# A change to a kernel

A Trainium2 kernel in raw Bass. Each change is traced through the code before it is run; then its result is given, and at the end why.

## The inputs

The reference program's inputs, by name, type and shape:

~~~text
x: float32 [4, 512, 512]
ctx_1024: float32 [4, 512, 256]
L0_attn_Wqkv_w: float32 [4096, 512]
L0_attn_Wqkv_b: float32 [4096]
L0_attn_lambda_q1: float32 [128]
L0_attn_lambda_k1: float32 [128]
L0_attn_lambda_q2: float32 [128]
L0_attn_lambda_k2: float32 [128]
L0_attn_subln_w: float32 [256]
L0_attn_out_w: float32 [512, 2048]
L0_attn_out_b: float32 [512]
L0_xattn_in_proj_w: float32 [512, 256]
L0_xattn_conv_w: float32 [512, 1, 4]
L0_xattn_conv_b: float32 [512]
L0_xattn_x_proj_w: float32 [48, 512]
L0_xattn_dt_proj_w: float32 [512, 16]
L0_xattn_dt_proj_b: float32 [512]
L0_xattn_A_log: float32 [512, 16]
L0_xattn_D: float32 [512]
L0_ffn_sw1: float32 [256, 512]
L0_ffn_swg: float32 [256, 512]
L0_ffn_sw2: float32 [512, 256]
L0_ffn_rw1: float32 [16, 256, 128]
L0_ffn_rwg: float32 [16, 256, 128]
L0_ffn_rw2: float32 [16, 128, 256]
L0_ffn_Wg: float32 [16, 512]
L0_ffn_Wdown: float32 [128, 512]
L0_ffn_Wup: float32 [512, 128]
L0_ffn_biases: float32 [16]
~~~

## The kernel

This version passes the check below. Parts that the changes do not touch are left out, as marked.

~~~python
import math
from contextlib import ExitStack
import concourse.bass as bass
from concourse import mybir
F32 = mybir.dt.float32
F32R = mybir.dt.float32r
BF16 = mybir.dt.bfloat16
ALU = mybir.AluOpType
ACT = mybir.ActivationFunctionType
AX = mybir.AxisListType
P = 128
B, T, HID = 4, 512, 512
KT = HID // P
TT = T // P
G = 4
HD = 128
# ... lines 17 to 20 left out
SCALE = HD ** -0.5
EPS = 1e-5
NEG = -1e30
CT = 4
NS = 16
RANK = 16
TAPS = 4
CTX = 256
NE = 16
LAT = 128
TOPK = 8
ROUTE_SCALE = 2.5
ATANH = (2.0000000078777487, 0.6666631593508026, 0.40024853723499904,
         0.27961418834331303, 0.2817465726538725)
WGT = 0
# ... lines 36 to 38 left out
WDN = SW2 + 2 * HID
WUP = WDN + KT * LAT
RW = WUP + HID
WCOLS = RW + NE * 768
def rsqrt_newton(dve, step, y, v, tmp):
    step(dve.scalar_tensor_tensor(tmp, y, -0.5, y, ALU.mult, ALU.mult))
    step(dve.tensor_tensor(tmp, tmp, v, ALU.mult))
    step(dve.scalar_tensor_tensor(y, tmp, 1.5, y, ALU.add, ALU.mult))
def chained(engine, sem):
    count = [0]
    def step(ins):
        count[0] += 1
        ins.then_inc(sem, 1)
        engine.wait_ge(sem, count[0])
    return step
def clear(nc, sems):
    nums = [s.num for s in sems]
    assert nums == list(range(nums[0], nums[0] + len(nums)))
    nc.vector.sem_clear(range(nums[0], nums[-1] + 1))
    nc.all_engine_barrier(sem_only=True)
def setup(nc, d, s):
    with ExitStack() as ctx:
        def sb(name, shape, dt=F32):
            return ctx.enter_context(nc.sbuf_tensor(name, shape, dt))
# ... lines 63 to 66 left out
        alog = sb("alog", [P, CT * NS])
        sems = [ctx.enter_context(nc.semaphore(n)) for n in
                ("loaded", "cleared", "const_done", "lam_step", "act_step")]
        loaded, cleared, const_done, lam_step, act_step = sems
        with nc.Block() as block:
            @block.sync
            def _(sp):
                for n in range(4):
                    sp.dma_start(lams[:, n, :], d["lam"][n:n + 1, :].broadcast_to([P, P])).then_inc(loaded, 16)
                sp.dma_start(alog[:, :], d["alog"]).then_inc(loaded, 16)
                sp.dma_start(s["Dcol"][:, :], d["Dcol"]).then_inc(loaded, 16)
            @block.gpsimd
            def _(pool):
                nc.gpsimd.memset(s["ident"][:, :], 0.0).then_inc(cleared, 1)
                nc.gpsimd.memset(s["identb"][:, :], 0.0).then_inc(cleared, 1)
                nc.gpsimd.memset(s["maskb"][:, :], 0.0).then_inc(cleared, 1)
                pool.wait_ge(cleared, 3)
                for m in ("ident", "identb"):
                    nc.gpsimd.affine_select(out=s[m][:, :], in_=s[m][:, :], compare_op=ALU.not_equal, fill=1.0,
                                            base=0, pattern=[[-1, P]], channel_multiplier=1).then_inc(const_done, 1)
                nc.gpsimd.affine_select(out=s["maskb"][:, :], in_=s["maskb"][:, :], compare_op=ALU.is_ge, fill=NEG,
                                        base=0, pattern=[[-1, P]], channel_multiplier=1).then_inc(const_done, 1)
                nc.gpsimd.memset(s["ones"][:, :], 1.0).then_inc(const_done, 1)
                nc.gpsimd.memset(s["two"][:, :], 2.0).then_inc(const_done, 1)
                pool.wait_ge(const_done, 5)
            @block.vector
            def _(dve):
                step = chained(dve, lam_step)
                dve.wait_ge(loaded, 96)
                for n in range(2):
                    step(nc.vector.tensor_tensor(prod[:, n, :], lams[:, 2 * n, :], lams[:, 2 * n + 1, :], ALU.mult))
                step(nc.vector.reduce_sum(lsum[:, :], prod[:, :, :], AX.X))
                dve.wait_ge(act_step, 2)
                step(nc.vector.tensor_tensor(s["neglam"][:, :], lexp[:, 1:2], lexp[:, 0:1], ALU.subtract))
                step(nc.vector.tensor_scalar(s["neglam"][:, :], s["neglam"][:, :], -LAMBDA_INIT, None, ALU.add))
                step(nc.vector.tensor_scalar(s["negA"][:, :], s["negA"][:, :], -1.0, None, ALU.mult))
            @block.scalar
            def _(act):
                act.wait_ge(loaded, 96)
                nc.scalar.activation(s["negA"][:, :], alog[:, :], ACT.Exp).then_inc(act_step, 1)
                act.wait_ge(lam_step, 3)
                nc.scalar.activation(lexp[:, :], lsum[:, :], ACT.Exp).then_inc(act_step, 1)
def scan_inputs(nc, d, s):
    with ExitStack() as ctx:
        def sb(name, shape, dt=F32):
            return ctx.enter_context(nc.sbuf_tensor(name, shape, dt))
        win = sb("win", [P, 2, CT * P])
# ... lines 114 to 368 stand in the diff
NM = 4 * IT
NPROJ = 8 * IT
AHEAD = 7
TILE_COL = (QC, QC + HD, 0, HD, 2 * HD, 3 * HD, QC + KC, QC + KC + HD)
NPIECE = B * CT * NS
NSTATE = B * NS
NDRIVE = 2 * NSTATE
NB = 2
NSTAGE = 12
def split_pairs(g):
    table = {}
    for c in range(8):
        at = 8 * (4 * g - 1) + (c - 5 if c < 6 else c - 4)
# ... lines 382 to 387 left out
def attend_and_scan(nc, d, s):
    with ExitStack() as ctx:
        def sb(name, shape, dt=F32):
            return ctx.enter_context(nc.sbuf_tensor(name, shape, dt))
        def pair(name, shape):
            return sb(name + "_hi", shape, F32R), sb(name + "_lo", shape, F32R)
        def ps(name, shape):
            return ctx.enter_context(nc.psum_tensor(name, shape, F32))
        w = pair("w", [P, KT, GC])
        ow = pair("ow", [P, 4, HID])
        stage = sb("w_stage", [P, 2, KT * HD])
        bias = sb("qk_bias", [P, G, 6])
# ... lines 400 to 411 left out
        acc = sb("acc_sb", [P, 2, HID])
# ... lines 413 to 423 left out
        dtu = sb("dtu_sb", [P, CT, T])
# ... lines 425 to 431 left out
        psO = ps("psO", [P, HID])
        dA = ps("dA", [P, T])
        names = ("bias_loaded", "bias_scaled", "subln_scaled", "one_done", "stage_loaded0", "stage_loaded1",
                 "stage_hi", "stage_lo", "vb_loaded", "vb_hi", "vb_lo", "xa_loaded", "xb_loaded",
                 "proj_done", "proj_hi", "proj_lo", "scores_done", "max_done", "exp_done", "comb_step", "probs_done",
                 "pt_done", "pt_hi", "pt_lo", "pv_done", "sq_done", "var_done", "var_step", "ln_done", "guess_done",
# ... lines 438 to 442 left out
        sems = [ctx.enter_context(nc.semaphore(n)) for n in names]
        S = dict(zip(names, sems))
# ... lines 445 to 452 left out
        def half(buf, h):
            return buf[:, 2 * h:2 * h + 2, :].rearrange("p c t -> p (c t)")
        with nc.Block() as block:
            @block.sync
            def _(sp):
                def load_stage(n):
                    g, c = divmod(n, NSTAGE)
                    buf = stage[:, n % 2, :]
# ... lines 461 to 495 left out
                def store_acc(m):
                    sp.wait_ge(S["acc_done"], m + 1)
                    sp.dma_start(acc_rows("acc", m), acc[:, m % 2, :]).then_inc(S[f"acc_stored{m % 2}"], 16)
                def store_y(b, h):
                    sp.wait_ge(S["piece_done"], 2 * NS * (b + 1) - 1 + h)
                    sp.dma_start(d["y"][b][:, 2 * h * T:2 * (h + 1) * T], half(y, h)).then_inc(S["y_stored"], 16)
# ... lines 502 to 508 left out
                sp.dma_start(bias[:, :, :], d["qk_bias"].rearrange("g p n -> p g n")).then_inc(S["bias_loaded"], 16)
# ... lines 510 to 527 left out
                for p in range(NM + 2):
# ... lines 529 to 545 left out
                    if r == 1 and 0 < b < B:
                        sp.wait_ge(S["y_stored"], 32 * b)
# ... lines 548 to 551 left out
                    if r == NS - 1 and b + 1 < B:
                        sp.wait_ge(S["dbu_done"], 2 * NS * (b + 1))
# ... lines 554 to 568 left out
                    if r == NS - 2 and b + 1 < B:
                        sp.wait_ge(S["dbu_done"], 2 * NS * (b + 1) - 1)
# ... lines 571 to 574 left out
                    if r == 0 and 0 < b < B:
                        sp.wait_ge(S["y_stored"], 32 * b - 16)
# ... lines 577 to 581 left out
                sp.wait_ge(S["y_stored"], 32 * B)
            @block.tensor
            def _(pe):
                def project(r):
# ... lines 586 to 593 left out
                    if c < 2:
                        for m in range(2):
                            for k in range(KT):
                                mm = three(psP[:, m * CTX:(m + 1) * CTX], w, x,
                                           lambda a: a[:, k, TILE_COL[m]:TILE_COL[m] + HD],
                                           lambda a: a[:, k, c * CTX:(c + 1) * CTX], k == 0, k == KT - 1)
                    elif c < 6:
                        c0 = TILE_COL[c]
                        for k in range(KT):
                            mm = three(psP[:, :], w, x, lambda a: a[:, k, c0:c0 + HD], lambda a: a[:, k, :],
                                       k == 0, k == KT - 1)
                    else:
                        if c == 6 and j == 0:
                            pe.wait_ge(S["vb_lo"], g + 1)
                        for t in range(2):
# ... lines 609 to 614 left out
                            mm = nc.tensor.matmul(out, one[:, :], vb[1][:, :], start=False, stop=True)
                    mm.then_inc(S["proj_done"], 1)
                def scores(u):
# ... lines 618 to 624 left out
                    for m in range(2):
                        three(psS[:, u % 2, m, 0:wd], qT, kT, lambda a: a[:, it % 2, 2 * h + m, qt * P:wd],
                              lambda a: a[:, it % 2, m, 0:wd], True, False)
                        mm = nc.tensor.matmul(psS[:, u % 2, m, qt * P:wd], s["identb"][:, :], s["maskb"][:, :],
                                              start=False, stop=True)
                    mm.then_inc(S["scores_done"], 1)
                def turn_probs(u):
                    pe.wait_ge(S["probs_done"], u + 1)
                    for kt in range(width(u) // P):
                        mm = nc.tensor.transpose(psS[:, u % 2, 0, kt * P:(kt + 1) * P],
                                                 prob[:, u % 2, kt * P:(kt + 1) * P], s["ident"][:, :])
                    mm.then_inc(S["pt_done"], 1)
                def values(m):
# ... lines 638 to 643 left out
                    for h in range(2):
                        pe.wait_ge(S["pt_lo"], 2 * m + h + 1)
                        for kt in range(nk):
                            mm = three(psPV[:, h, :], pT, v, lambda a: a[:, h, kt, :],
                                       lambda a: a[:, it % 2, kt, :], kt == 0, kt == nk - 1)
                    mm.then_inc(S["pv_done"], 1)
                def turn_heads(m):
# ... lines 651 to 653 left out
                    for r in range(4):
                        mm = nc.tensor.transpose(psO[:, r * P:(r + 1) * P],
                                                 head[:, r // 2, (r % 2) * P:(r % 2 + 1) * P], s["ident"][:, :])
                    mm.then_inc(S["ot_done"], 1)
                def project_out(m):
# ... lines 659 to 661 left out
                    for r in range(4):
                        mm = three(psO[:, :], hT, ow, lambda a: a[:, r, :], lambda a: a[:, r, :], r == 0, r == 3)
# ... lines 664 to 753 left out
                def guess(m):
                    act.wait_ge(S["var_done"], 2 * m + 2)
                    nc.scalar.activation(rms[:, m % 2, :], var[:, m % 2, :], ACT.Ln, scale=2.0) \
                        .then_inc(S["ln_done"], 1)
                    act.wait_ge(S["ln_done"], m + 1)
                    nc.scalar.activation(rms[:, m % 2, :], rms[:, m % 2, :], ACT.Exp, scale=-0.5) \
                        .then_inc(S["guess_done"], 1)
# ... lines 761 to 985 left out
                def drive(k):
                    state, h = divmod(k, 2)
                    b, r = divmod(state, NS)
                    pool.wait_ge(S[f"b_loaded{state % NB}"], 16 * (state // NB + 1))
                    if r == 0:
                        pool.wait_ge(S[f"dtu_loaded{h}"], 16 * (b + 1))
                    if k >= 4:
                        pool.wait_ge(S["piece_done"], k - 3)
                    nc.gpsimd.tensor_tensor(st[:, k % 4], dtu[:, 2 * h:2 * h + 2, :],
                                            Bn[:, state % NB, :].unsqueeze(1).broadcast_to([P, 2, T]),
                                            ALU.mult).then_inc(S["dbu_done"], 1)
# ... lines 997 to 1038 left out
UNITS = [("s", 0, t) for t in range(2)] + [("e", e, t) for e in range(NE) for t in range(2)]
# ... lines 1040 to 1050 left out
def expert_phase(nc, d, s):
    with ExitStack() as ctx:
        def sb(name, shape, dt=F32):
            return ctx.enter_context(nc.sbuf_tensor(name, shape, dt))
# ... lines 1055 to 1061 left out
        X = [sb(f"x{n}", [P, TT, HID]) for n in range(2)]
# ... lines 1063 to 1097 left out
        S = {n: ctx.enter_context(nc.semaphore(n)) for n in names}
# ... lines 1099 to 1164 left out
        def guess(act, b, i):
            act.wait_ge(S["var_done"], 2 * b + i)
            nc.scalar.activation(rstd[:, :], var[:, :], ACT.Ln).then_inc(S["ln_done"], 1)
            act.wait_ge(S["ln_done"], 2 * b + i)
            nc.scalar.activation(rstd[:, :], rstd[:, :], ACT.Exp, scale=-0.5).then_inc(S["guess_done"], 1)
# ... lines 1170 to 1261 left out
        with nc.Block() as block:
# ... lines 1263 to 1299 left out
            def _(pe):
                def up(b, n):
                    kind, e, t = UNITS[n]
                    N = NU * b + n
# ... lines 1304 to 1324 left out
                def down(b, n):
                    _, e, t = UNITS[n]
                    N = NU * b + n
# ... lines 1328 to 1333 left out
                def shared(b, t):
                    N = NU * b
# ... lines 1336 to 1346 left out
                def turn_weights(b):
                    pe.wait_ge(S["route_done"], b + 1)
                    for t in range(TT):
                        mm = nc.tensor.transpose(psM[0:NE, t * P:(t + 1) * P], sel[:, t, :], s["ident"][:, :])
                    mm.then_inc(S["wT_ps"], 1)
                def latent(b):
                    wait_gbank(pe, "xl", b, 0)
                    for k in range(KT):
                        mm = three(gbank("xl", b, 0), cw, x2T, lambda a: a[:, WDN + k * LAT:WDN + (k + 1) * LAT],
# ... lines 1356 to 1359 left out
                for t in range(TT):
                    pe.wait_ge(S["x2_done"], t + 1)
                    for k in range(KT):
                        mm = nc.tensor.transpose(psU[:, k, t * P:(t + 1) * P], X[0][:, t, k * P:(k + 1) * P],
# ... lines 1364 to 1398 left out
            def _(act):
                def relu_square(b, n):
                    N = NU * b + n
# ... lines 1402 to 1408 left out
                    nc.scalar.activation(act_[:, N % 3, :], act_[:, N % 3, :], ACT.Square).then_inc(S["square_done"], 1)
                def high(b, n):
                    N = NU * b + n
# ... lines 1412 to 1418 left out
                    nc.scalar.copy(hid[0][:, N % 3, :], psU[:, N % 4, :]).then_inc(S["hid_hi"], 1)
                def lat_high(b):
# ... lines 1421 to 1423 left out
                    nc.scalar.copy(lat[0], psA[:, :]).then_inc(S["lat_hi"], 1)
                def last_guess(b):
                    act.wait_ge(S["last_var"], b + 1)
                    nc.scalar.activation(rstd[:, :], var[:, :], ACT.Ln).then_inc(S["last_ln"], 1)
                    act.wait_ge(S["last_ln"], b + 1)
                    nc.scalar.activation(rstd[:, :], rstd[:, :], ACT.Exp, scale=-0.5).then_inc(S["last_guess"], 1)
# ... lines 1430 to 1449 left out
                for b in range(B):
                    for n in range(NU):
                        if n == 0 and b > 0:
                            high(b - 1, NU - 1)
                        if n == 1:
                            high(b, 0)
                            act.wait_ge(S["xl_done"], b + 1)
                            nc.scalar.copy(xl[0][:, :], gbank("xl", b, 0)).then_inc(S["xl_hi"], 1)
# ... lines 1458 to 1465 left out
                        if n == 0:
                            act.wait_ge(S["wT_ps"], b + 1)
                            nc.scalar.copy(wT, psM[0:NE, :]).then_inc(S["wT_sb"], 1)
# ... lines 1469 to 1484 left out
            def _(pool):
                pool.wait_ge(S["rows_loaded"], 32)
                for n in range(TT):
                    prepare_pool(pool, 0, "x0", 0, n)
                chunk_low(pool, 0)
                for n in range(CT):
                    prepare_pool(pool, 0, "yx", 0, n)
                for n in range(1, EARLY):
                    chunk_low(pool, n)
                for b in range(B):
                    for n in range(NU):
                        _, e, t = UNITS[n]
                        if n >= 2:
                            E = NE * b + e
                            N = NU * b + n
                            pool.wait_ge(S["square_done"], N + 1)
                            pool.wait_ge(S[f"wb_loaded{E % 3}"], 16 * (E // 3 + 1))
                            nc.gpsimd.tensor_tensor(act_[:, N % 3, :], act_[:, N % 3, :], wb[:, E % 3, :], ALU.mult) \
                                .then_inc(S["weighted"], 1)
                        if b == 0:
                            for m in SPLIT_AT.get(n, ()):
                                chunk_low(pool, m)
                        for piece in PREPARE.get(n, ()) if b + 1 < B else ():
                            prepare_pool(pool, b + 1, *piece)
            @block.vector
            def _(dve):
# ... lines 1511 to 1530 left out
                def low(b, n):
                    N = NU * b + n
                    dve.wait_ge(S["hid_hi"], N + 1)
                    nc.vector.tensor_tensor(hid[1][:, N % 3, :], psU[:, N % 4, :], f32(hid[0][:, N % 3, :]),
                                            ALU.subtract).then_inc(S["hid_lo"], 1)
                def prod(b, n):
                    N = NU * b + n
                    dve.wait_ge(S["up_done"], N + 1)
                    if n < 2:
                        dve.wait_ge(S["square_done"], N + 1)
# ... lines 1541 to 1548 left out
                def lat_low(b):
                    dve.wait_ge(S["lat_hi"], b + 1)
                    nc.vector.tensor_tensor(lat[1], psA[:, :], f32(lat[0]), ALU.subtract).then_inc(S["lat_lo"], 1)
                def add_out(b, t):
# ... lines 1553 to 1558 left out
                    if t == TT - 1:
                        nc.vector.tensor_scalar(var[:, :], mv[:, :, 1], EPS, None, ALU.add).then_inc(S["last_var"], 1)
                def last_norm(b, t):
# ... lines 1562 to 1565 left out
                    nc.vector.tensor_scalar(x[:, t, :], x[:, t, :], mv[:, t, 0:1], rstd[:, t:t + 1],
                                            ALU.subtract, ALU.mult).then_inc(S["out_done"], 1)
# ... lines 1568 to 1604 left out
def layer(nc, d):
    with ExitStack() as ctx:
        def sb(name, shape, dt=F32):
            return ctx.enter_context(nc.sbuf_tensor(name, shape, dt))
        s = {
            "ident": sb("ident", [P, P]), "identb": sb("identb", [P, P], BF16), "maskb": sb("maskb", [P, P], BF16),
            "ones": sb("ones", [1, P]), "neglam": sb("neglam", [P, 1]), "negA": sb("negA", [P, CT * NS]),
            "Dcol": sb("Dcol", [P, CT]), "two": sb("two", [P, 1]),
# ... lines 1613 to 1617 left out
def lay_out(inputs):
# ... lines 1619 to 1634 left out
    scan_cols = np.concatenate([rows(i["L0_xattn_conv_w"].reshape(CT * P, TAPS), CT),
# ... lines 1636 to 1642 left out
    cw = np.concatenate([flat(i["L0_ffn_Wg"].T, KT), flat(i["L0_ffn_sw1"].T, KT), flat(i["L0_ffn_swg"].T, KT), flat(i["L0_ffn_sw2"].T, 2),
                         flat(i["L0_ffn_Wdown"].T, KT), i["L0_ffn_Wup"].T,
                         routed], axis=1)
    return {
        "x": x.reshape(B * T, HID),
        "xT": x.transpose(0, 2, 1).reshape(B, KT, P, T),
        "w": np.stack(ws), "qk_bias": np.stack(qkb), "v_bias": np.stack(vb),
        "ow": np.stack([rows(ow[g * 512:(g + 1) * 512], 4).reshape(P, -1) for g in range(G)]),
        "subln": i["L0_attn_subln_w"].reshape(2, P).T,
        "lam": lam, "out_b": i["L0_attn_out_b"][None, :],
        "ctxT": i["ctx_1024"].transpose(0, 2, 1).reshape(B, 2, P, T),
        "inT": i["L0_xattn_in_proj_w"].T, "xpT": i["L0_xattn_x_proj_w"].T, "dtT": i["L0_xattn_dt_proj_w"].T,
        "scan_cols": scan_cols,
# ... lines 1656 to 1662 stand in the diff
    import concourse.bacc as bacc
    from concourse.bass_utils import run_bass_kernel_spmd as run
    nc = bacc.Bacc("TRN2", target_bir_lowering=False, num_devices=1)
    arrays, d = {}, {}
    for name, a in lay_out(inputs).items():
        a = np.ascontiguousarray(a)
        arrays[f"in_{name}"] = a
        d[name] = nc.dram_tensor(f"in_{name}", a.shape, mybir.dt.from_np(a.dtype), kind="ExternalInput").ap()
    for name, shape in SCRATCH.items():
        d[name] = nc.dram_tensor(f"scratch_{name}", shape, F32, kind="Internal").ap()
    d["out"] = nc.dram_tensor("out", (B * T, HID), F32, kind="ExternalOutput").ap()
    layer(nc, d)
    r = run(nc, [arrays], core_ids=[0])
    return r.results[0]["out"].reshape(B, T, HID)
~~~

## The check

Each version is built for the chip and then run in the instruction-level simulator with its race detector on. The run must end, and the outputs must be finite and agree with the reference within bounds. A version can fail by a data race, a semaphore race, a deadlock, NaN or inf, wrong values, a read of memory that it has not written, or a refusal by the build. The simulator fills memory that was never written with NaN and refuses most reads of bytes that still belong to an earlier tile. The race detector takes semaphore waits and drains, with what follows from them, as order. Queue order serves between TensorE's matmuls and transposes, except in the row-tile case below; on another engine it does not order a compute instruction's write after an earlier compute instruction's read, whatever the distance. It also counts as data races, when nothing orders them, two engines on one PSUM bank and 32-partition quadrant, reads included; two matmuls from different row tiles of one tiling mode into one bank and quadrant; and two Pool instructions in which different Q7 cores both read or both write the same 16 partitions, the cores being counted from each operand's start partition. A wait on an engine's compute instruction covers its earlier compute instructions. Most reads of SBUF or PSUM bytes last written under another tensor's name are refused, padding included.

## Change 1, to the kernel above

~~~diff
--- before.py
+++ after.py
@@ -114,255 +114,285 @@
         wxp = sb("wxp", [P, CT, RANK + 2 * NS])
         wdt = sb("wdt", [RANK, CT * P])
         cols = sb("scan_cols", [P, CT, TAPS + 2])
-        ctxT = sb("ctxT", [P, 2, T])
+        ctxT = sb("ctxT", [P, 2, 2, T])
         xpad = sb("xpad", [P, CT, TAPS - 1 + T])
-        conv = sb("conv", [P, CT, T])
         th = sb("tanh", [P, CT, T])
-        u = sb("u", [P, CT, T])
+        u = sb("u", [P, 2, CT, T])
         xdbl = sb("xdbl", [RANK + 2 * NS, T])
-        ub = sb("u_back", [P, CT, T])
         v = sb("v", [P, CT, T])
         e = sb("e", [P, CT, T])
         z = sb("z", [P, CT, T])
         z2 = sb("z2", [P, CT, T])
-        q = sb("q", [P, CT, T])
+        dt = sb("dt", [P, CT, T])
+        dtu = sb("dtu", [P, CT, T])
         ud = sb("u_skip", [P, CT, T])
         xraw = sb("x_raw", [P, KT * T])
         xhi = sb("x_split_hi", [P, KT * T], F32R)
         xlo = sb("x_split_lo", [P, KT * T], F32R)
         psX = ctx.enter_context(nc.psum_tensor("psX", [P, CT, T], F32))
-        psV = ctx.enter_context(nc.psum_tensor("psV", [P, 2, T], F32))
-        psD = ctx.enter_context(nc.psum_tensor("psD", [RANK + 2 * NS, T], F32))
-        w_loaded = ctx.enter_context(nc.semaphore("w_loaded"))
-        pad_zero = ctx.enter_context(nc.semaphore("pad_zero"))
-        halved = ctx.enter_context(nc.semaphore("halved"))
-        names = ("ctx_loaded", "ub_loaded", "inproj_done", "pad_done", "conv_step", "tanh_done", "u_done",
-                 "xdbl_ps", "xdbl_sb", "dt_ps", "v_done", "act_step", "guess_done", "recip_step", "recip_done",
-                 "z_done", "square_step", "square_done", "poly_step", "dt_done", "dtu_done", "dtu_last", "stored",
-                 "raw_loaded", "x_hi", "x_lo", "ud_done")
+        psV = ctx.enter_context(nc.psum_tensor("psV", [P, CT, T], F32))
+        psD = psX[0:RANK + 2 * NS, CT - 1, :]
+        names = ("in_loaded", "cols_loaded", "xp_loaded", "dt_loaded", "ctx_loaded0", "ctx_loaded1", "raw_loaded",
+                 "pad_zero", "halved", "inproj_done", "pad_done", "conv_step", "tanh_done", "u_done", "xdbl_ps",
+                 "xdbl_sb", "dt_ps", "v_done", "act_step", "guess_done", "recip_step", "recip_done", "z_done",
+                 "square_step", "square_done", "poly_step", "dt_done", "dtu_done", "dtu_last", "x_hi", "x_lo", "ud_done",
+                 "bc_stored", "xs_stored", "y_stored", "dt_stored0", "dt_stored1", "dtu_stored0", "dtu_stored1")
         sems = [ctx.enter_context(nc.semaphore(n)) for n in names]
         S = dict(zip(names, sems))
-        def load_ctx(sp, b, sem):
-            sp.dma_start(ctxT[:, :, :], d["ctxT"][bass.ds(b, 1), :, :, :].rearrange("b k p t -> p (b k) t")) \
-                .then_inc(sem, 16)
-        def load_raw(sp, b, sem):
-            sp.dma_start(xraw[:, :].rearrange("p (k t) -> p k t", k=KT),
-                         d["xT"][bass.ds(b, 1), :, :, :].rearrange("b k p t -> p (b k) t")).then_inc(sem, 16)
+        CH = KT * T // 2
+        def half(buf, h):
+            return buf[:, 2 * h:2 * h + 2, :]
         with nc.Block() as block:
             @block.sync
             def _(sp):
-                sp.dma_start(win[:, :, :], d["inT"].rearrange("(k p) n -> p k n", p=P)).then_inc(w_loaded, 16)
-                sp.dma_start(wxp[:, :, :], d["xpT"].rearrange("(k p) n -> p k n", p=P)).then_inc(w_loaded, 16)
-                sp.dma_start(wdt[:, :], d["dtT"]).then_inc(w_loaded, 16)
-                sp.dma_start(cols[:, :, :], d["scan_cols"]).then_inc(w_loaded, 16)
-                load_ctx(sp, 0, w_loaded)
-                load_raw(sp, 0, w_loaded)
-                sp.wait_ge(w_loaded, 96)
-            @block.gpsimd
-            def _(pool):
-                nc.gpsimd.memset(xpad[:, :, 0:TAPS - 1], 0.0).then_inc(pad_zero, 1)
-                pool.wait_ge(pad_zero, 1)
-            @block.vector
-            def _(dve):
-                dve.wait_ge(w_loaded, 96)
-                nc.vector.tensor_scalar(cols[:, :, 0:TAPS + 1], cols[:, :, 0:TAPS + 1], 0.5, None, ALU.mult) \
-                    .then_inc(halved, 1)
-        CH = KT * T // 2
-        def stages(front, back):
-            def half(buf, h):
-                return buf[:, 2 * h:2 * h + 2, :]
-            with nc.Block(no_gpsimd_drain=True) as block:
-                @block.sync
-                def _(sp):
-                    def store(name, b, h, buf):
-                        sp.dma_start(d[name][bass.ds(b, 1), :, 2 * h * T:2 * (h + 1) * T].rearrange("b p n -> p (b n)"),
-                                     half(buf, h).rearrange("p c t -> p (c t)")).then_inc(S["stored"], 16)
-                    if back is not None:
-                        sp.dma_start(ub[:, :, :].rearrange("p c t -> p (c t)"),
-                                     d["u"][bass.ds(back, 1), :, :].rearrange("b p n -> p (b n)")) \
-                            .then_inc(S["ub_loaded"], 16)
-                    if front is not None:
-                        sp.wait_ge(S["inproj_done"], CT)
-                        load_ctx(sp, (front + 1) & (B - 1), S["ctx_loaded"])
-                    if back is not None:
-                        sp.wait_ge(S["dt_done"], 1)
-                        store("dt", back, 0, q)
-                        sp.wait_ge(S["dtu_done"], 1)
-                        store("dtu", back, 0, z)
-                    if front is not None:
+                def load_ctx(b):
+                    sp.dma_start(ctxT[:, b % 2, :, :], d["ctxT"][b].rearrange("k p t -> p k t")) \
+                        .then_inc(S[f"ctx_loaded{b % 2}"], 16)
+                def load_raw(b):
+                    sp.dma_start(xraw[:, :].rearrange("p (k t) -> p k t", k=KT), d["xT"][b].rearrange("k p t -> p k t")) \
+                        .then_inc(S["raw_loaded"], 16)
+                def store(name, b, h, buf, sem):
+                    sp.dma_start(d[name][b][:, 2 * h * T:2 * (h + 1) * T], half(buf, h).rearrange("p c t -> p (c t)")) \
+                        .then_inc(S[sem], 16)
+                sp.dma_start(win[:, :, :], d["inT"].rearrange("(k p) n -> p k n", p=P)).then_inc(S["in_loaded"], 16)
+                load_ctx(0)
+                sp.dma_start(cols[:, :, :], d["scan_cols"]).then_inc(S["cols_loaded"], 16)
+                sp.dma_start(wxp[:, :, :], d["xpT"].rearrange("(k p) n -> p k n", p=P)).then_inc(S["xp_loaded"], 16)
+                sp.dma_start(wdt[:, :], d["dtT"]).then_inc(S["dt_loaded"], 16)
+                load_raw(0)
+                load_ctx(1)
+                for p in range(B + 1):
+                    if p > 0:
+                        sp.wait_ge(S["xdbl_sb"], p)
+                        sp.dma_start(d["bc"][p - 1], xdbl[RANK:, :]).then_inc(S["bc_stored"], 16)
+                    if p + 2 < B:
+                        sp.wait_ge(S["inproj_done"], CT * (p + 1))
+                        load_ctx(p + 2)
+                    if p < B:
+                        sp.wait_ge(S["x_lo"], 2 * (p + 1))
+                        for n, buf in enumerate((xhi, xlo)):
+                            sp.dma_start(d["xs"][p, n], buf[:, :].bitcast(F32)).then_inc(S["xs_stored"], 16)
+                    if p + 1 < B:
+                        load_raw(p + 1)
+                    if p > 0:
+                        sp.wait_ge(S["dt_done"], 2 * p - 1)
+                        store("dt", p - 1, 0, dt, "dt_stored0")
+                        sp.wait_ge(S["ud_done"], CT * p)
                         for h in range(2):
-                            sp.wait_ge(S["u_done"], h + 1)
-                            store("u", front, h, u)
-                        sp.wait_ge(S["xdbl_sb"], 1)
-                        sp.dma_start(d["bc"][bass.ds(front, 1), :, :].rearrange("b p n -> p (b n)"),
-                                     xdbl[RANK:, :]).then_inc(S["stored"], 16)
-                    if front is not None:
-                        sp.wait_ge(S["x_lo"], 2)
-                        for n, buf in enumerate((xhi, xlo)):
-                            sp.dma_start(d["xs"][bass.ds(front, 1), n, :, :].rearrange("b p n -> p (b n)"),
-                                         buf[:, :].bitcast(F32)).then_inc(S["stored"], 16)
-                        load_raw(sp, (front + 1) & (B - 1), S["raw_loaded"])
-                    if back is not None:
-                        sp.wait_ge(S["ud_done"], CT)
-                        for h in range(2):
-                            store("y", back, h, ud)
-                        sp.wait_ge(S["dt_done"], 2)
-                        store("dt", back, 1, q)
-                        sp.wait_ge(S["dtu_last"], 1)
-                        store("dtu", back, 1, z)
-                    if front is not None:
-                        sp.wait_ge(S["ctx_loaded"], 16)
-                        sp.wait_ge(S["raw_loaded"], 16)
-                    sp.wait_ge(S["stored"], 16 * (5 * (front is not None) + 6 * (back is not None)))
-                @block.tensor
-                def _(pe):
-                    def project(c):
-                        if front is not None:
-                            for k in range(2):
-                                mm = nc.tensor.matmul(psX[:, c, :], win[:, k, c * P:(c + 1) * P], ctxT[:, k, :],
-                                                      start=k == 0, stop=k == 1)
-                            mm.then_inc(S["inproj_done"], 1)
-                    def dt_project(c):
-                        if back is not None:
-                            if c >= 2:
-                                pe.wait_ge(S["v_done"], c - 1)
-                            nc.tensor.matmul(psV[:, c % 2, :], wdt[:, c * P:(c + 1) * P], xdbl[0:RANK, :],
-                                             start=True, stop=True).then_inc(S["dt_ps"], 1)
-                    for h in range(2):
-                        project(2 * h)
-                        dt_project(2 * h)
-                        dt_project(2 * h + 1)
-                        project(2 * h + 1)
-                    if front is not None:
+                            store("y", p - 1, h, ud, "y_stored")
+                        sp.wait_ge(S["dtu_done"], 2 * p - 1)
+                        store("dtu", p - 1, 0, dtu, "dtu_stored0")
+                        sp.wait_ge(S["dt_done"], 2 * p)
+                        store("dt", p - 1, 1, dt, "dt_stored1")
+                        if p < B:
+                            sp.wait_ge(S["dtu_done"], 2 * p)
+                        else:
+                            sp.wait_ge(S["dtu_last"], 1)
+                        store("dtu", p - 1, 1, dtu, "dtu_stored1")
+                sp.wait_ge(S["bc_stored"], 16 * B)
+                sp.wait_ge(S["xs_stored"], 32 * B)
+                sp.wait_ge(S["y_stored"], 32 * B)
+                for h in range(2):
+                    sp.wait_ge(S[f"dt_stored{h}"], 16 * B)
+                    sp.wait_ge(S[f"dtu_stored{h}"], 16 * B)
+            @block.tensor
+            def _(pe):
+                def project(b, c):
+                    if b >= B:
+                        return
+                    if c == 0:
+                        pe.wait_ge(S[f"ctx_loaded{b % 2}"], 16 * (b // 2 + 1))
+                    if b > 0:
+                        pe.wait_ge(S["u_done"], 2 * (b - 1) + c // 2 + 1)
+                        if c == CT - 1:
+                            pe.wait_ge(S["xdbl_sb"], b)
+                    for k in range(2):
+                        mm = nc.tensor.matmul(psX[:, c, :], win[:, k, c * P:(c + 1) * P], ctxT[:, b % 2, k, :],
+                                              start=k == 0, stop=k == 1)
+                    mm.then_inc(S["inproj_done"], 1)
+                def dt_project(b, c):
+                    if b < 0:
+                        return
+                    pe.wait_ge(S["xdbl_sb"], b + 1)
+                    if b > 0:
+                        pe.wait_ge(S["dt_done"], 2 * (b - 1) + c // 2 + 1)
+                    nc.tensor.matmul(psV[:, c, :], wdt[:, c * P:(c + 1) * P], xdbl[0:RANK, :],
+                                     start=True, stop=True).then_inc(S["dt_ps"], 1)
+                pe.wait_ge(S["in_loaded"], 16)
+                for p in range(B + 1):
+                    project(p, 0)
+                    if p == 1:
+                        pe.wait_ge(S["dt_loaded"], 16)
+                    dt_project(p - 1, 0)
+                    dt_project(p - 1, 1)
+                    project(p, 1)
+                    project(p, 2)
+                    project(p, 3)
+                    dt_project(p - 1, 2)
+                    dt_project(p - 1, 3)
+                    if p < B:
+                        if p == 0:
+                            pe.wait_ge(S["xp_loaded"], 16)
                         for c in range(CT):
-                            pe.wait_ge(S["u_done"], c // 2 + 1)
-                            mm = nc.tensor.matmul(psD[:, :], wxp[:, c, :], u[:, c, :], start=c == 0, stop=c == CT - 1)
+                            pe.wait_ge(S["u_done"], 2 * p + c // 2 + 1)
+                            mm = nc.tensor.matmul(psD, wxp[:, c, :], u[:, p % 2, c, :], start=c == 0, stop=c == CT - 1)
                         mm.then_inc(S["xdbl_ps"], 1)
-                @block.scalar
-                def _(act):
-                    def pad(c):
-                        if front is not None:
-                            act.wait_ge(S["inproj_done"], c + 1)
-                            nc.scalar.copy(xpad[:, c, TAPS - 1:], psX[:, c, :]).then_inc(S["pad_done"], 1)
-                    def square(h):
-                        if back is not None:
-                            act.wait_ge(S["z_done"], h + 1)
-                            nc.scalar.activation(half(z2, h), half(z, h), ACT.Square).then_inc(S["square_step"], 1)
-                            act.wait_ge(S["square_step"], h + 1)
-                            nc.scalar.activation(half(q, h), half(z2, h), ACT.Copy, scale=ATANH[4]) \
-                                .then_inc(S["square_done"], 1)
-                    step = chained(act, S["act_step"])
-                    if front is not None:
+            @block.scalar
+            def _(act):
+                step = chained(act, S["act_step"])
+                def pad(b, c):
+                    if b < B:
+                        act.wait_ge(S["inproj_done"], CT * b + c + 1)
+                        nc.scalar.copy(xpad[:, c, TAPS - 1:], psX[:, c, :]).then_inc(S["pad_done"], 1)
+                def magnitude(b, h):
+                    if b >= 0:
+                        for c in (2 * h, 2 * h + 1):
+                            act.wait_ge(S["dt_ps"], CT * b + c + 1)
+                            nc.scalar.activation(v[:, c, :], psV[:, c, :], ACT.Identity,
+                                                 bias=cols[:, c, TAPS + 1:TAPS + 2]).then_inc(S["v_done"], 1)
+                        act.wait_ge(S["v_done"], CT * b + 2 * h + 2)
+                        step(nc.scalar.activation(half(z, h), half(v, h), ACT.Abs))
+                def guess(b, h):
+                    if b >= 0:
+                        step(nc.scalar.activation(half(e, h), half(z, h), ACT.Exp, scale=-1.0))
+                        step(nc.scalar.activation(half(z2, h), half(e, h), ACT.Ln, bias=s["two"][:, :]))
+                        nc.scalar.activation(half(psV, h), half(z2, h), ACT.Exp, scale=-1.0) \
+                            .then_inc(S["guess_done"], 1)
+                def square(b, h):
+                    if b >= 0:
+                        act.wait_ge(S["z_done"], 2 * b + h + 1)
+                        nc.scalar.activation(half(z2, h), half(z, h), ACT.Square).then_inc(S["square_step"], 1)
+                        act.wait_ge(S["square_step"], 2 * b + h + 1)
+                        nc.scalar.activation(half(psV, h), half(z2, h), ACT.Copy, scale=ATANH[4]) \
+                            .then_inc(S["square_done"], 1)
+                act.wait_ge(S["cols_loaded"], 16)
+                for p in range(B + 1):
+                    if p > 0:
+                        act.wait_ge(S["xdbl_ps"], p)
+                        if p > 1:
+                            act.wait_ge(S["bc_stored"], 16 * (p - 1))
+                        nc.scalar.copy(xdbl[:, :], psD).then_inc(S["xdbl_sb"], 1)
+                    pad(p, 0)
+                    magnitude(p - 1, 0)
+                    pad(p, 1)
+                    guess(p - 1, 0)
+                    pad(p, 2)
+                    pad(p, 3)
+                    magnitude(p - 1, 1)
+                    guess(p - 1, 1)
+                    if p < B:
+                        act.wait_ge(S["raw_loaded"], 16 * (p + 1))
+                        if p > 0:
+                            act.wait_ge(S["xs_stored"], 32 * p)
                         for n in range(2):
                             cut = slice(n * CH, (n + 1) * CH)
                             nc.scalar.copy(xhi[:, cut], xraw[:, cut]).then_inc(S["x_hi"], 1)
-                    for h in range(2):
-                        pad(2 * h)
-                        if back is not None:
-                            for c in (2 * h, 2 * h + 1):
-                                act.wait_ge(S["dt_ps"], c + 1)
-                                nc.scalar.activation(v[:, c, :], psV[:, c % 2, :], ACT.Identity,
-                                                     bias=cols[:, c, TAPS + 1:TAPS + 2]).then_inc(S["v_done"], 1)
-                            act.wait_ge(S["v_done"], 2 * h + 2)
-                            step(nc.scalar.activation(half(z, h), half(v, h), ACT.Abs))
-                        pad(2 * h + 1)
-                        if back is not None:
-                            step(nc.scalar.activation(half(e, h), half(z, h), ACT.Exp, scale=-1.0))
-                            step(nc.scalar.activation(half(z2, h), half(e, h), ACT.Ln, bias=s["two"][:, :]))
-                            nc.scalar.activation(half(q, h), half(z2, h), ACT.Exp, scale=-1.0) \
-                                .then_inc(S["guess_done"], 1)
-                    square(0)
-                    if front is not None:
+                    square(p - 1, 0)
+                    if p < B:
                         for c in range(CT):
-                            act.wait_ge(S["conv_step"], 8 * (c // 2) + 7 + c % 2)
-                            nc.scalar.activation(th[:, c, :], conv[:, c, :], ACT.Tanh).then_inc(S["tanh_done"], 1)
+                            act.wait_ge(S["conv_step"], 16 * p + 8 * (c // 2) + 7 + c % 2)
+                            nc.scalar.activation(th[:, c, :], psX[:, c, :], ACT.Tanh).then_inc(S["tanh_done"], 1)
                         nc.scalar.preload_act_table_set("natural_log_exp_and_others")
-                    square(1)
-                    if back is not None:
-                        act.wait_ge(S["ub_loaded"], 16)
+                    square(p - 1, 1)
+                    if p > 0:
+                        if p > 1:
+                            act.wait_ge(S["y_stored"], 32 * (p - 1))
                         for c in range(CT):
-                            nc.scalar.activation(ud[:, c, :], ub[:, c, :], ACT.Copy, scale=s["Dcol"][:, c:c + 1]) \
-                                .then_inc(S["ud_done"], 1)
-                    if front is not None:
-                        act.wait_ge(S["xdbl_ps"], 1)
-                        nc.scalar.copy(xdbl[:, :], psD[:, :]).then_inc(S["xdbl_sb"], 1)
-                @block.gpsimd
-                def _(pool):
-                    if front is not None:
+                            nc.scalar.activation(ud[:, c, :], u[:, (p - 1) % 2, c, :], ACT.Copy,
+                                                 scale=s["Dcol"][:, c:c + 1]).then_inc(S["ud_done"], 1)
+            @block.gpsimd
+            def _(pool):
+                def scaled(b, h):
+                    if b >= 0:
+                        pool.wait_ge(S["recip_done"], 2 * b + h + 1)
+                        nc.gpsimd.tensor_tensor(half(z, h), half(z2, h), half(e, h), ALU.mult) \
+                            .then_inc(S["z_done"], 1)
+                def drive(b, h):
+                    pool.wait_ge(S["dt_done"], 2 * b + h + 1)
+                    if b > 0:
+                        pool.wait_ge(S[f"dtu_stored{h}"], 16 * b)
+                    nc.gpsimd.tensor_tensor(half(dtu, h), half(dt, h), half(u[:, b % 2], h), ALU.mult) \
+                        .then_inc(S["dtu_done"], 1)
+                nc.gpsimd.memset(xpad[:, :, 0:TAPS - 1], 0.0).then_inc(S["pad_zero"], 1)
+                for p in range(B + 1):
+                    scaled(p - 1, 0)
+                    scaled(p - 1, 1)
+                    if p < B:
                         for n in range(2):
                             cut = slice(n * CH, (n + 1) * CH)
-                            pool.wait_ge(S["x_hi"], n + 1)
+                            pool.wait_ge(S["x_hi"], 2 * p + n + 1)
                             nc.gpsimd.tensor_tensor(xlo[:, cut], xraw[:, cut], xhi[:, cut].bitcast(F32), ALU.subtract) \
                                 .then_inc(S["x_lo"], 1)
-                    if back is not None:
-                        def scaled(h):
-                            pool.wait_ge(S["recip_done"], h + 1)
-                            nc.gpsimd.tensor_tensor(half(z, h), half(z2, h), half(e, h), ALU.mult) \
-                                .then_inc(S["z_done"], 1)
-                        scaled(0)
-                        scaled(1)
-                        pool.wait_ge(S["ub_loaded"], 16)
-                        pool.wait_ge(S["dt_done"], 1)
-                        nc.gpsimd.tensor_tensor(half(z, 0), half(q, 0), half(ub, 0), ALU.mult) \
-                            .then_inc(S["dtu_done"], 1)
-                @block.vector
-                def _(dve):
-                    def convolve(h):
-                        for n in range(2 * TAPS):
-                            j, c = n // 2, 2 * h + n % 2
-                            if j == 0:
-                                dve.wait_ge(S["pad_done"], c + 1)
-                                ins = nc.vector.tensor_scalar(conv[:, c, :], xpad[:, c, 0:T], cols[:, c, 0:1],
-                                                              cols[:, c, TAPS:TAPS + 1], ALU.mult, ALU.add)
-                            else:
-                                dve.wait_ge(S["conv_step"], 8 * h + n - 1)
-                                ins = nc.vector.scalar_tensor_tensor(conv[:, c, :], xpad[:, c, j:j + T],
-                                                                     cols[:, c, j:j + 1], conv[:, c, :],
-                                                                     ALU.mult, ALU.add)
-                            ins.then_inc(S["conv_step"], 1)
-                    def reciprocal(h):
-                        dve.wait_ge(S["guess_done"], h + 1)
-                        nc.vector.scalar_tensor_tensor(half(z2, h), half(e, h), 2.0, half(q, h), ALU.add, ALU.mult) \
+                    if p > 0:
+                        drive(p - 1, 0)
+                        if p < B:
+                            drive(p - 1, 1)
+            @block.vector
+            def _(dve):
+                step = chained(dve, S["poly_step"])
+                def convolve(b, h):
+                    if b >= B:
+                        return
+                    for n in range(2 * TAPS):
+                        j, c = n // 2, 2 * h + n % 2
+                        if j == 0:
+                            dve.wait_ge(S["pad_done"], CT * b + c + 1)
+                            ins = nc.vector.tensor_scalar(psX[:, c, :], xpad[:, c, 0:T], cols[:, c, 0:1],
+                                                          cols[:, c, TAPS:TAPS + 1], ALU.mult, ALU.add)
+                        else:
+                            dve.wait_ge(S["conv_step"], 16 * b + 8 * h + n - 1)
+                            ins = nc.vector.scalar_tensor_tensor(psX[:, c, :], xpad[:, c, j:j + T],
+                                                                 cols[:, c, j:j + 1], psX[:, c, :],
+                                                                 ALU.mult, ALU.add)
+                        ins.then_inc(S["conv_step"], 1)
+                def reciprocal(b, h):
+                    if b >= 0:
+                        dve.wait_ge(S["guess_done"], 2 * b + h + 1)
+                        nc.vector.scalar_tensor_tensor(half(z2, h), half(e, h), 2.0, half(psV, h), ALU.add, ALU.mult) \
                             .then_inc(S["recip_step"], 1)
-                        dve.wait_ge(S["recip_step"], h + 1)
-                        nc.vector.scalar_tensor_tensor(half(z2, h), half(z2, h), 2.0, half(q, h),
+                        dve.wait_ge(S["recip_step"], 2 * b + h + 1)
+                        nc.vector.scalar_tensor_tensor(half(z2, h), half(z2, h), 2.0, half(psV, h),
                                                        ALU.subtract, ALU.mult).then_inc(S["recip_done"], 1)
-                    def silu(h):
-                        dve.wait_ge(S["tanh_done"], 2 * h + 2)
-                        dve.wait_ge(S["conv_step"], 8 * h + 8)
-                        nc.vector.scalar_tensor_tensor(half(u, h), half(th, h), 1.0, half(conv, h), ALU.add, ALU.mult) \
-                            .then_inc(S["u_done"], 1)
-                    def softplus(h, step):
-                        dve.wait_ge(S["square_done"], h + 1)
-                        for n in (3, 2, 1):
-                            step(nc.vector.scalar_tensor_tensor(half(q, h), half(q, h), ATANH[n], half(z2, h),
-                                                                ALU.add, ALU.mult))
-                        step(nc.vector.scalar_tensor_tensor(half(q, h), half(q, h), ATANH[0], half(z, h),
-                                                            ALU.add, ALU.mult))
-                        nc.vector.scalar_tensor_tensor(half(q, h), half(v, h), 0.0, half(q, h),
-                                                       ALU.max, ALU.subtract).then_inc(S["dt_done"], 1)
-                    step = chained(dve, S["poly_step"])
-                    for h in range(2):
-                        if front is not None:
-                            convolve(h)
-                        if back is not None:
-                            reciprocal(h)
-                    if back is not None:
-                        dve.wait_ge(S["ub_loaded"], 16)
-                        softplus(0, step)
-                    if front is not None:
-                        silu(0)
-                        silu(1)
-                    if back is not None:
-                        softplus(1, step)
-                        dve.wait_ge(S["dt_done"], 2)
-                        nc.vector.tensor_tensor(half(z, 1), half(q, 1), half(ub, 1), ALU.mult) \
-                            .then_inc(S["dtu_last"], 1)
-            clear(nc, sems)
-        stages(0, None)
-        with nc.Fori(0, B - 1) as b:
-            stages(b + 1, b)
-        stages(None, B - 1)
+                def silu(b, h):
+                    if b < B:
+                        dve.wait_ge(S["tanh_done"], CT * b + 2 * h + 2)
+                        dve.wait_ge(S["conv_step"], 16 * b + 8 * h + 8)
+                        if b >= 2:
+                            dve.wait_ge(S["dtu_done"], 2 * (b - 2) + h + 1)
+                            dve.wait_ge(S["ud_done"], CT * (b - 1))
+                        nc.vector.scalar_tensor_tensor(half(u[:, b % 2], h), half(th, h), 1.0, half(psX, h),
+                                                       ALU.add, ALU.mult).then_inc(S["u_done"], 1)
+                def softplus(b, h):
+                    if b < 0:
+                        return
+                    dve.wait_ge(S["square_done"], 2 * b + h + 1)
+                    q = half(psV, h)
+                    for n in (3, 2, 1):
+                        step(nc.vector.scalar_tensor_tensor(q, q, ATANH[n], half(z2, h), ALU.add, ALU.mult))
+                    step(nc.vector.scalar_tensor_tensor(q, q, ATANH[0], half(z, h), ALU.add, ALU.mult))
+                    if b > 0:
+                        dve.wait_ge(S[f"dt_stored{h}"], 16 * b)
+                        dve.wait_ge(S["dtu_done"], 2 * (b - 1) + h + 1)
+                    nc.vector.scalar_tensor_tensor(half(dt, h), half(v, h), 0.0, q, ALU.max, ALU.subtract) \
+                        .then_inc(S["dt_done"], 1)
+                dve.wait_ge(S["cols_loaded"], 16)
+                nc.vector.tensor_scalar(cols[:, :, 0:TAPS + 1], cols[:, :, 0:TAPS + 1], 0.5, None, ALU.mult) \
+                    .then_inc(S["halved"], 1)
+                dve.wait_ge(S["halved"], 1)
+                dve.wait_ge(S["pad_zero"], 1)
+                for p in range(B + 1):
+                    convolve(p, 0)
+                    reciprocal(p - 1, 0)
+                    convolve(p, 1)
+                    reciprocal(p - 1, 1)
+                    softplus(p - 1, 0)
+                    silu(p, 0)
+                    silu(p, 1)
+                    softplus(p - 1, 1)
+                dve.wait_ge(S["dt_done"], 2 * B)
+                nc.vector.tensor_tensor(half(dtu, 1), half(dt, 1), half(u[:, (B - 1) % 2], 1), ALU.mult) \
+                    .then_inc(S["dtu_last"], 1)
+        clear(nc, sems)
 Q_TILES = (1, 2, 0, 3)
 IT = G * B
 NU_ATT = 8 * IT
@@ -1656,7 +1686,7 @@
         "alog": flat(i["L0_xattn_A_log"], CT), "Dcol": i["L0_xattn_D"].reshape(CT, P).T,
         "cw": cw, "route_b": i["L0_ffn_biases"][None, :],
     }
-SCRATCH = {"acc": (B * T, HID), "u": (B, P, CT * T), "dt": (B, P, CT * T), "dtu": (B, P, CT * T),
+SCRATCH = {"acc": (B * T, HID), "dt": (B, P, CT * T), "dtu": (B, P, CT * T),
            "bc": (B, 2 * NS, T), "xs": (B, 2, P, KT * T), "y": (B, P, CT * T), "wT": (B, NE, T)}
 def kernel(**inputs):
     import numpy as np
~~~

### Trace

1. The diff, hunk by hunk.
 - Buffers: `ctxT` doubles and `u` becomes `[P, 2, CT, T]`. `conv`, `ub` and `q` go; `dt` and `dtu` arrive.
 - PSUM: `psV` grows to CT banks, and `psD` becomes `psX[0:RANK + 2 * NS, CT - 1, :]`.
 - Semaphores: `w_loaded` and `stored` split per purpose, and all counts become cumulative.
 - Control: `stages` plus `nc.Fori` become one Block with `for p in range(B + 1)` on every engine.
 - Convolution now lives in `psX`, and the softplus polynomial in `psV`.
 - `dtu` is formed by `drive` on Pool, and by DVE for the last half.
 - The scratch tensor `u` is dropped from `SCRATCH`.

2. Space. `psX` takes 4 x 2 KiB and `psV` takes 4 x 2 KiB, so 16 KiB, exactly the 8 banks. In SBUF, one [P, 4, 512] fp32 buffer is 8 KiB. `ctxT` 8, `xpad` about 8, `th` 8, `u` 16, seven of v/e/z/z2/dt/dtu/ud 56, the three x buffers 24 and the weights about 9 KiB give roughly 130 KiB. This fits.

3. Operand legality. `convolve` takes `xpad` from SBUF and `psX` from PSUM, so one PSUM tensor input. `silu` takes `th` and `psX`. `softplus` takes `q` in PSUM with `z2`, `z` or `v` in SBUF. `reciprocal` takes `e` or `z2` with `psV`. The Trainium skill's PSUM page allows one PSUM tensor input and 4-byte writes; both hold. Pool touches `xpad`, `z2`, `e`, `z`, `dt`, `u`, `dtu`, `xraw`, `xhi` and `xlo`, all SBUF. No refusal follows.

4. Does the start-up hang? Ahead of its loop SP loads without waits. PE waits `in_loaded` 16 and `ctx_loaded0` 16, then projects c=0..3, so `inproj_done` = 4. ACT pads four times, splits x after `raw_loaded` 16, then waits `conv_step` 7, 8, 15, 16. DVE gives 8 steps per half, 16 in all. `reciprocal(-1, ...)` and `softplus(-1, ...)` do nothing. `silu(0,0)` needs `tanh_done` 2 and `silu(0,1)` needs 4. Everything proceeds.

5. Phase 1. ACT waits `xdbl_ps` 1 and copies `psD` to `xdbl`, so `xdbl_sb` = 1. PE's `project(1, 3)` waits `xdbl_sb` 1, so the next bank-3 projection does follow the read of `psD`. `dt_project(0, c)` also waits `xdbl_sb` 1. At p=2 `softplus(1, 0)` waits `dt_stored0` 16, issued by SP at p=1 after `dt_done` 1. SP at p=1 first needs `x_lo` 4, which Pool reaches after `scaled(0,1)`; that depends on `guess_done` 2 and does not need SP's trip p=1. No cycle.

6. The alias `psD`. Its bytes are bank 3 of `psX`, partitions 0 to 47, quadrants 0 and 1. Who still uses bank 3 when the first `psD` matmul starts? For p=0 the code is:
 `pe.wait_ge(S["u_done"], 2 * p + c // 2 + 1)`
 `mm = nc.tensor.matmul(psD, wxp[:, c, :], u[:, p % 2, c, :], start=c == 0, ...)`
 With c=0 the wait is `u_done` >= 1, c=1 the same, and c=2 and 3 wait for 2. The first write to bank 3 therefore needs only `silu(0, 0)`.

7. What does `silu(0, 0)` cover? It waits `tanh_done` 2 and `conv_step` 8. DVE issues `convolve(0,1)` before it, so the convolution of bank 3 is earlier on the queue and is covered. `silu(0, 1)` comes after it: it reads `half(psX, 1)`, banks 2 and 3, and gives the second `u_done`. ACT's Tanh for c=3 reads `psX[:, 3, :]` and gives `tanh_done` 4, which `silu(0, 0)` does not wait for.

8. Is PE held by anything else? At p=0 the remaining waits are `xp_loaded` 16 and the context and weight loads, none of which follows `silu(0, 1)`. So the matmul with start=True overwrites bank 3 while ACT's Tanh of c=3 and DVE's `silu(0, 1)` still have reads of it to make. No semaphore path leads from those reads to the write. Middle trip p=2: PE waits `u_done` 5 while `silu(2,1)` gives 6. `dt_project(1, 3)` before it waits `dt_done` 2 and `xdbl_sb` 2, both from before `silu(2, 1)`. Nothing orders it there either. Last front trip p=3 waits 7 against 8. The fault repeats in every front phase.

9. Severity. The PSUM page says two engines on the same bank and quadrant must be kept apart by semaphore. Here the bytes themselves are also shared. The old `psD` was its own tensor, so its early start for c=0 was harmless.

10. The other alias, `psV`. ACT reads bank c into `v` after `dt_ps` c+1, then Abs waits `v_done`. `guess` writes `half(psV, h)` only afterwards, following completion of Ln. DVE reads it after `guess_done`. `square` rewrites it after `z_done`, which follows `recip_done`. The next `dt_project` waits `dt_done` for that half. Closed by `pe.wait_ge(S["dt_done"], 2 * (b - 1) + c // 2 + 1)`.

11. `u` reuse at b=2: `silu` waits `dtu_done` and `ud_done` 4. PE's read of `u[:, 0]` in phase 0 precedes `xdbl_ps` 1, which ACT awaits before the `ud_done` increments. Closed.

12. The final `dtu` half. Pool's `drive` waits `dtu_stored{h}`, but at p=4 only `drive(3, 0)` runs. DVE writes `half(dtu, 1)` after `dt_done` 8. The previous reader is SP's `store("dtu", 2, 1, ...)`. DVE has waited `dt_stored1` 48, the DMA issued before that store, and `dtu_done` 6. Neither covers `dtu_stored1` 48. An earlier DMA's completion does not stand for a later one's. A second unordered pair, much later.

13. Semaphore counts. `dtu_done` ends at 2 x 3 + 1 = 7, and SP's p=4 wait `2 * p - 1` is 7. Paired DMAs on `y_stored` and `xs_stored` are awaited only at multiples of 32, with the next pair held behind ACT work that has waited. No semaphore race stands out.

14. Weighing. The build should go through and no cycle is seen. The forecast is a data race at p=0: PE's first `psD` matmul against the bank-3 reads by ACT's Tanh and DVE's `silu(0, 1)`, missing order on every schedule. Wrong values could follow from the same overwrite, but the race is met first. The `dtu` store race in step 12 ranks second.

Verdict before the run: it fails with a data race (chance of passing: 3 in 100).

### Result

The version failed with a data race.

~~~text
PsumBankConflict: PSUM bank conflict (core 0): PE WRITE(psX) and the earlier Activation READ(psX) both use PSUM bank 3, partitions 0-31, and nothing orders them: the earlier instruction is Activation instruction #12 and engine PE is only synchronized with Activation instructions through #10.
Prior Instruction I-354 : ACT Activation wait:S[conv_step]>=16 out=[dt.float32@tanh_set+1536:[[2048, 128], [1, 512]]] in=[dt.float32@psX_set+1536:[[2048, 128], [1, 512]], 0, 1, 0] func=ActivationFunctionType.Tanh  update:S[tanh_done]++1
Current Instruction I-215 :  PE Matmult wait:S[u_done]>=1 out=[dt.float32@psX_set+1536:[[2048, 48], [1, 512]]] in=[dt.float32@u_set:[[4096, 128], [1, 512]], dt.float32@wxp_set:[[192, 128], [1, 48]]] start_tensor_calc=True stop_tensor_calc=False tile_size=(128, 64) tile_position=(0, 0) 
~~~

## Trying a fix

Steps 6 to 8 found it: I-215, waiting only u_done >= 1, starts psD in bank 3 while Tanh instruction #12 (I-354) still reads it; PE knows ACT through #10. All psD matmuls must follow silu(p, 1). Step 12's dtu_stored1 gap needs its wait too.

~~~diff
--- before.py
+++ after.py
@@ -235,5 +235,5 @@
                             pe.wait_ge(S["xp_loaded"], 16)
                         for c in range(CT):
-                            pe.wait_ge(S["u_done"], 2 * p + c // 2 + 1)
+                            pe.wait_ge(S["u_done"], 2 * p + 2)
                             mm = nc.tensor.matmul(psD, wxp[:, c, :], u[:, p % 2, c, :], start=c == 0, stop=c == CT - 1)
                         mm.then_inc(S["xdbl_ps"], 1)
@@ -391,4 +391,5 @@
                     softplus(p - 1, 1)
                 dve.wait_ge(S["dt_done"], 2 * B)
+                dve.wait_ge(S["dtu_stored1"], 16 * (B - 1))
                 nc.vector.tensor_tensor(half(dtu, 1), half(dt, 1), half(u[:, (B - 1) % 2], 1), ALU.mult) \
                     .then_inc(S["dtu_last"], 1)
~~~

The count 2 * p + 2 comes from silu(p, 1), which waited for all four Tanh reads, so both readers of bank 3 precede psD. It needs no later PE work. The second wait, 48, is met by SP's trip p=3, after dtu_done 6, so neither wait closes a cycle. The remaining risk is a hidden fault, such as a left-out use of the dropped scratch u or a pair the trace missed. Chance of passing: 85 in 100.

The patched version stopped with an error in the simulator.

~~~text
RuntimeError: Attempt to update semaphore #103 cw_loaded0 but uncleared and last updated by lam_step
~~~

### A second try, on top of the first

The first fault is gone and a fault it hid now shows: the message is about numbering, not order. Semaphore 103 was lam_step in setup and is cw_loaded0 in a later phase. setup raises lam_step to 6 and returns without the call clear(nc, sems), so a later owner inherits that value. The old scan phase took 27 names plus w_loaded, pad_zero and halved, 30 in all. The new names tuple takes 7 + 8 + 8 + 9 + 7 = 39. Those nine more likely carry allocation round to numbers that setup gave back. The repair must zero all five setup semaphores before any reuse. Calling clear after setup's Block does that for every later owner, and merging scan semaphores would disturb its per-purpose counts. The new scan phase already clears its whole list.

~~~diff
--- before.py
+++ after.py
@@ -107,4 +107,5 @@
                 act.wait_ge(lam_step, 3)
                 nc.scalar.activation(lexp[:, :], lsum[:, :], ACT.Exp).then_inc(act_step, 1)
+        clear(nc, sems)
 def scan_inputs(nc, d, s):
     with ExitStack() as ctx:
~~~

The call stands after setup's Block, where loaded 96, cleared 3, const_done 5, lam_step 6 and act_step 2 have all been awaited, and it adds a barrier before the next phase. It relies on the five numbers being consecutive, which allocation in one list at the start makes likely. What remains is an uncleared semaphore of a left-out phase, or a fault in the expert phase that the stop hid. Chance of passing: 85 in 100.

The patched version passed the check.

The pass confirms both repairs together: the wait for `2 * p + 2` and the cleared setup semaphores. It was not run on a chip. This cures the faults. It gives up the overlap of the c=0 and c=1 psD matmuls with `silu(p, 1)`. The `dtu_stored1` wait rests on the code, since no run reported that pair or tested it alone. How number 103 came round rests on allocation that is not printed.

## Why change 1 failed

The deciding rule is in the message and the check: accesses by two engines to one bank and quadrant need an order. The PSUM page of the Trainium skill supports it. The first kernel was protected by a separate `psD` tensor.

A chip would likely be harmed (not run). PE overwrites partitions 0-47 of bank 3, which Tanh and `silu(0, 1)` still need, and simultaneous access raises `PSUM_COLLISION`.

The second fault that the runs showed has its own rule: a semaphore number that an earlier name has left above zero must be brought back to zero, as `clear` does, before it is updated under a new name; the waits here count up from zero. In the first kernel setup left its numbers uncleared as well, but that kernel passed, so no later phase updated them under another name while they were uncleared; the smaller scan list is the likely reason.

The last write of `half(dtu, 1)` by DVE, against the store of batch 2, is a further fault by the code.

The trace in hindsight. The forecast of a data race was right, and steps 6 to 8 decided it. The result confirms the Tanh read of bank 3 against the first psD matmul. The read by `silu(0, 1)` follows from the code but is not in the message. The `dtu` doubt of step 12 is not reported by any run; the code supports it, and the patched version waits for 48. Step 13 weighed the counts within the scan phase but not the reuse of semaphore numbers across phases, which stopped the first try. None of the deciding steps rested on left-out lines.

To carry over. When a matmul result is moved into a bank of a tensor that is still in use, list every remaining reader of that bank on each engine and check that the wait before the first overwriting matmul, not the last of the group, covers all of them. When a change adds semaphores, check also that each phase clears its own before their numbers can be used again.
